# Reordering the last head group's normalisation, the first-batch gate and the TensorE filler around the final projection

A Trainium2 kernel in raw Bass, reviewed for correctness before it was run.

## The reference

~~~python
import numpy as np
import jax
import jax.numpy as jnp
def _softmax(x, axis=-1):
    return jax.nn.softmax(x, axis=axis)
def _gelu(x):
    return jax.nn.gelu(x, approximate=True)
def _silu(x):
    return jax.nn.silu(x)
def _sigmoid(x):
    return jax.nn.sigmoid(x)
def _layernorm(x, axis=-1, eps=1e-05):
    m = jnp.mean(x, axis=axis, keepdims=True)
    v = jnp.var(x, axis=axis, keepdims=True)
    return (x - m) / jnp.sqrt(v + eps)
def _scatter_add(tgt, idx, src, axis=0):
    return tgt.at[idx].add(src)
def _segment_sum(src, seg, n):
    return jax.ops.segment_sum(src, seg, n)
kernel_name = 'mk_xattn_ffn_d2_seqx_r8_25041c'
def setup_inputs(seed: int=0):
    np.random.seed(seed)
    _w = jnp.asarray
    def _rec_inputs():
        import jax
        import jax.numpy as jnp
        _rk = jax.random.key(seed)
        x = -0.0002928 + 1 * jax.random.normal(jax.random.fold_in(_rk, 1), (2, 512, 128), jnp.float32)
        _lenS = 512 - jax.random.randint(jax.random.fold_in(_rk, 7), (2,), 0, max(1, 512 // 4) + 1, jnp.int32)
        _lenS2 = 154 - jax.random.randint(jax.random.fold_in(_rk, 8), (2,), 0, max(1, 154 // 4) + 1, jnp.int32)
        _ctx_1024P = jax.random.normal(jax.random.fold_in(_rk, 11), (2, 16, 128), jnp.float32)
        _ctx_1024c = jax.random.dirichlet(jax.random.fold_in(_rk, 511), 0.3 * jnp.ones((16,), jnp.float32), (2, 154))
        _ctx_1024t = jnp.einsum('bsk,bkd->bsd', _ctx_1024c, _ctx_1024P)
        _ctx_1024t = _ctx_1024t * jax.lax.rsqrt(jnp.mean(jnp.square(_ctx_1024t)) + 1e-12) * 0.953939
        ctx_1024 = -1.39393e-06 + 0.999914 * (_ctx_1024t + 0.3 * jax.random.normal(jax.random.fold_in(_rk, 611), (2, 154, 128), jnp.float32))
        _validS = jnp.arange(512)[None, :] < _lenS[:, None]
        _validS2 = jnp.arange(154)[None, :] < _lenS2[:, None]
        _causal = jnp.tril(jnp.ones((512, 512), dtype=bool))
        mask_BxSxS2_bk0 = jnp.logical_not(jnp.broadcast_to(_validS2[:, None, :], (2, 512, 154)))
        return (x, ctx_1024, mask_BxSxS2_bk0)
    x, ctx_1024, mask_BxSxS2_bk0 = _rec_inputs()
    def _L0_xattn_setup():
        import jax, jax.numpy as jnp
        import numpy as np
        EMBED_DIM = 128
        NUM_HEADS = 16
        HEAD_DIM = EMBED_DIM // NUM_HEADS
        B, T_Q, T_K = (2, 256, 256)
        key = jax.random.key(seed)
        ks = jax.random.split(key, 11)
        s = 1.0 / np.sqrt(EMBED_DIM)
        return {'query': jax.random.normal(ks[0], (B, T_Q, EMBED_DIM), jnp.float32), 'key': jax.random.normal(ks[1], (B, T_K, EMBED_DIM), jnp.float32), 'value': jax.random.normal(ks[2], (B, T_K, EMBED_DIM), jnp.float32), 'Wq': jax.random.normal(ks[3], (EMBED_DIM, EMBED_DIM), jnp.float32) * s, 'bq': jnp.zeros((EMBED_DIM,), jnp.float32), 'Wk': jax.random.normal(ks[4], (EMBED_DIM, EMBED_DIM), jnp.float32) * s, 'bk': jnp.zeros((EMBED_DIM,), jnp.float32), 'Wv': jax.random.normal(ks[5], (EMBED_DIM, EMBED_DIM), jnp.float32) * s, 'bv': jnp.zeros((EMBED_DIM,), jnp.float32), 'Wo': jax.random.normal(ks[6], (EMBED_DIM, EMBED_DIM), jnp.float32) * s, 'bo': jnp.zeros((EMBED_DIM,), jnp.float32)}
    _L0_xattn_all = _L0_xattn_setup()
    _L0_xattn_in = {k: v for k, v in _L0_xattn_all.items() if k in ('Wq', 'bq', 'Wk', 'bk', 'Wv', 'bv', 'Wo', 'bo')}
    del _L0_xattn_all
    def _L0_ffn_setup():
        import jax, jax.numpy as jnp
        import numpy as np
        B, S, D = (4, 512, 128)
        DD = 4 * D
        N_EXPERTS = 8
        CAPACITY = 1.0
        LN_EPS = 1e-05
        key = jax.random.key(seed)
        ks = jax.random.split(key, 8)
        s1 = 1.0 / np.sqrt(D)
        s2 = 1.0 / np.sqrt(DD)
        return {'x': jax.random.normal(ks[0], (B, S, D), jnp.float32), 'gate_w': jax.random.normal(ks[1], (N_EXPERTS, D), jnp.float32) * 0.02, 'ln_w': jnp.ones((D,), jnp.float32), 'ln_b': jnp.zeros((D,), jnp.float32), 'fc1s': jax.random.normal(ks[2], (N_EXPERTS, DD, D), jnp.float32) * s1, 'b1s': jax.random.normal(ks[3], (N_EXPERTS, DD), jnp.float32) * s1, 'fc2s': jax.random.normal(ks[4], (N_EXPERTS, D, DD), jnp.float32) * s2, 'b2s': jax.random.normal(ks[5], (N_EXPERTS, D), jnp.float32) * s2}
    _L0_ffn_all = _L0_ffn_setup()
    _L0_ffn_in = {k: v for k, v in _L0_ffn_all.items() if k in ('gate_w', 'ln_w', 'ln_b', 'fc1s', 'b1s', 'fc2s', 'b2s')}
    del _L0_ffn_all
    def _L1_xattn_setup():
        import jax, jax.numpy as jnp
        import numpy as np
        B, TQ, TK, D, ATTN = (16, 64, 256, 128, 128)
        key = jax.random.key(seed)
        k1, k2, k3, k4 = jax.random.split(key, 4)
        dec_out = jax.random.normal(k1, (B, TQ, D), dtype=jnp.float32)
        enc_out = jax.random.normal(k2, (B, TK, D), dtype=jnp.float32)
        enc_mask = jax.random.randint(k3, (B, TQ, TK), 0, 2) == 1
        W_attn = jax.random.normal(k4, (ATTN, 2 * D), dtype=jnp.float32) * (np.sqrt(6.0) * np.sqrt(6.0 / (2 * D + ATTN)))
        return {'dec_out': dec_out, 'enc_out': enc_out, 'enc_mask': enc_mask, 'W_attn': W_attn}
    _L1_xattn_all = _L1_xattn_setup()
    _L1_xattn_in = {k: v for k, v in _L1_xattn_all.items() if k in ('W_attn',)}
    del _L1_xattn_all
    def _L1_ffn_setup():
        import jax, jax.numpy as jnp
        import numpy as np
        H, I, E, K = (128, 64, 32, 8)
        B, S = (4, 128)
        def silu(x):
            return x * jax.nn.sigmoid(x)
        key = jax.random.key(seed)
        ks = jax.random.split(key, 14)
        def w(k, shape, fan_in):
            return jax.random.normal(k, shape, jnp.float32) / np.float32(np.sqrt(fan_in))
        return {'hidden_states': jax.random.normal(ks[0], (B, S, H), jnp.float32), 'Wr': w(ks[1], (H, E), H), 'br': jnp.zeros((E,), jnp.float32), 'Wg_s': w(ks[2], (H, I), H), 'bg_s': jnp.zeros((I,), jnp.float32), 'Wu_s': w(ks[3], (H, I), H), 'bu_s': jnp.zeros((I,), jnp.float32), 'Wd_s': w(ks[4], (I, H), I), 'bd_s': jnp.zeros((H,), jnp.float32), 'Wg': w(ks[5], (E, H, I), H), 'bg': jnp.zeros((E, I), jnp.float32), 'Wu': w(ks[6], (E, H, I), H), 'bu': jnp.zeros((E, I), jnp.float32), 'Wd': w(ks[7], (E, I, H), I), 'bd': jnp.zeros((E, H), jnp.float32)}
    _L1_ffn_all = _L1_ffn_setup()
    _L1_ffn_in = {k: v for k, v in _L1_ffn_all.items() if k in ('Wr', 'br', 'Wg_s', 'bg_s', 'Wu_s', 'bu_s', 'Wd_s', 'bd_s', 'Wg', 'bg', 'Wu', 'bu', 'Wd', 'bd')}
    del _L1_ffn_all
    return {'x': x, 'ctx_1024': ctx_1024, 'mask_BxSxS2_bk0': mask_BxSxS2_bk0, 'L0_xattn_Wq': _L0_xattn_in['Wq'], 'L0_xattn_bq': _L0_xattn_in['bq'], 'L0_xattn_Wk': _L0_xattn_in['Wk'], 'L0_xattn_bk': _L0_xattn_in['bk'], 'L0_xattn_Wv': _L0_xattn_in['Wv'], 'L0_xattn_bv': _L0_xattn_in['bv'], 'L0_xattn_Wo': _L0_xattn_in['Wo'], 'L0_xattn_bo': _L0_xattn_in['bo'], 'L0_ffn_gate_w': _L0_ffn_in['gate_w'], 'L0_ffn_ln_w': _L0_ffn_in['ln_w'], 'L0_ffn_ln_b': _L0_ffn_in['ln_b'], 'L0_ffn_fc1s': _L0_ffn_in['fc1s'], 'L0_ffn_b1s': _L0_ffn_in['b1s'], 'L0_ffn_fc2s': _L0_ffn_in['fc2s'], 'L0_ffn_b2s': _L0_ffn_in['b2s'], 'L1_xattn_W_attn': _L1_xattn_in['W_attn'], 'L1_ffn_Wr': _L1_ffn_in['Wr'], 'L1_ffn_br': _L1_ffn_in['br'], 'L1_ffn_Wg_s': _L1_ffn_in['Wg_s'], 'L1_ffn_bg_s': _L1_ffn_in['bg_s'], 'L1_ffn_Wu_s': _L1_ffn_in['Wu_s'], 'L1_ffn_bu_s': _L1_ffn_in['bu_s'], 'L1_ffn_Wd_s': _L1_ffn_in['Wd_s'], 'L1_ffn_bd_s': _L1_ffn_in['bd_s'], 'L1_ffn_Wg': _L1_ffn_in['Wg'], 'L1_ffn_bg': _L1_ffn_in['bg'], 'L1_ffn_Wu': _L1_ffn_in['Wu'], 'L1_ffn_bu': _L1_ffn_in['bu'], 'L1_ffn_Wd': _L1_ffn_in['Wd'], 'L1_ffn_bd': _L1_ffn_in['bd']}
def reference(x, ctx_1024, mask_BxSxS2_bk0, L0_xattn_Wq, L0_xattn_bq, L0_xattn_Wk, L0_xattn_bk, L0_xattn_Wv, L0_xattn_bv, L0_xattn_Wo, L0_xattn_bo, L0_ffn_gate_w, L0_ffn_ln_w, L0_ffn_ln_b, L0_ffn_fc1s, L0_ffn_b1s, L0_ffn_fc2s, L0_ffn_b2s, L1_xattn_W_attn, L1_ffn_Wr, L1_ffn_br, L1_ffn_Wg_s, L1_ffn_bg_s, L1_ffn_Wu_s, L1_ffn_bu_s, L1_ffn_Wd_s, L1_ffn_bd_s, L1_ffn_Wg, L1_ffn_bg, L1_ffn_Wu, L1_ffn_bu, L1_ffn_Wd, L1_ffn_bd):
    import jax
    import jax.numpy as jnp
    def _L0_xattn_ref(query, key, value, Wq, bq, Wk, bk, Wv, bv, Wo, bo):
        import jax, jax.numpy as jnp
        import numpy as np
        EMBED_DIM = 128
        NUM_HEADS = 16
        HEAD_DIM = EMBED_DIM // NUM_HEADS
        B, T_Q, T_K = (2, 256, 256)
        b, tq, _ = query.shape
        tk = key.shape[1]
        q = (query @ Wq.T + bq).reshape(b, tq, NUM_HEADS, HEAD_DIM).transpose(0, 2, 1, 3)
        k = (key @ Wk.T + bk).reshape(b, tk, NUM_HEADS, HEAD_DIM).transpose(0, 2, 1, 3)
        v = (value @ Wv.T + bv).reshape(b, tk, NUM_HEADS, HEAD_DIM).transpose(0, 2, 1, 3)
        scores = jnp.einsum('bhqd,bhkd->bhqk', q, k) / np.sqrt(HEAD_DIM)
        attn = jax.nn.softmax(scores, axis=-1)
        attn = jnp.nan_to_num(attn, nan=0.0)
        out = jnp.einsum('bhqk,bhkd->bhqd', attn, v)
        out = out.transpose(0, 2, 1, 3).reshape(b, tq, EMBED_DIM)
        return out @ Wo.T + bo
    def _L0_ffn_ref(x, gate_w, ln_w, ln_b, fc1s, b1s, fc2s, b2s):
        import jax, jax.numpy as jnp
        import numpy as np
        B, S, D = (4, 512, 128)
        DD = 4 * D
        N_EXPERTS = 8
        CAPACITY = 1.0
        LN_EPS = 1e-05
        og_shape = x.shape
        d = og_shape[-1]
        xf = x.reshape(-1, d)
        bs = xf.shape[0]
        n = gate_w.shape[0]
        k = int(bs * CAPACITY) // n
        scores = jax.nn.softmax(xf @ gate_w.T, axis=-1)
        vals, idx = jax.lax.top_k(scores.T, k)
        kept_w = vals.T
        kept_idx = idx.T
        flat_idx = kept_idx.reshape(-1)
        y = xf[flat_idx].reshape(k, n, d)
        mu = y.mean(-1, keepdims=True)
        var = ((y - mu) ** 2).mean(-1, keepdims=True)
        y = (y - mu) * jax.lax.rsqrt(var + LN_EPS) * ln_w + ln_b
        h = jnp.einsum('knd,nfd->knf', y, fc1s) + b1s
        h = jax.nn.gelu(h, approximate=True)
        out = jnp.einsum('knf,ndf->knd', h, fc2s) + b2s
        out = out * kept_w[..., None]
        xf = xf.at[flat_idx].add(out.reshape(k * n, d))
        return xf.reshape(og_shape)
    def _L1_xattn_ref(dec_out, enc_out, enc_mask, W_attn):
        import jax, jax.numpy as jnp
        import numpy as np
        B, TQ, TK, D, ATTN = (16, 64, 256, 128, 128)
        attn = jnp.einsum('bqd,bkd->bqk', dec_out, enc_out)
        attn = jnp.where(enc_mask, -jnp.inf, attn)
        attn = jax.nn.softmax(attn, axis=2)
        context = jnp.einsum('bqk,bkd->bqd', attn, enc_out)
        cat = jnp.concatenate([context, dec_out], axis=2)
        output = jnp.einsum('bqf,af->bqa', cat, W_attn)
        return output
    def _L1_ffn_ref(hidden_states, Wr, br, Wg_s, bg_s, Wu_s, bu_s, Wd_s, bd_s, Wg, bg, Wu, bu, Wd, bd):
        import jax, jax.numpy as jnp
        import numpy as np
        H, I, E, K = (128, 64, 32, 8)
        B, S = (4, 128)
        def silu(x):
            return x * jax.nn.sigmoid(x)
        b, s, h = hidden_states.shape
        T = b * s
        x = hidden_states.reshape(T, h)
        logits = jnp.dot(x.astype(jnp.float32), Wr) + br
        aff = jax.nn.sigmoid(logits)
        top_v, top_i = jax.lax.top_k(aff, K)
        top_w = top_v / (jnp.sum(top_v, axis=-1, keepdims=True) + 1e-09)
        top_w = top_w.astype(hidden_states.dtype)
        e_total = Wr.shape[1]
        w_full = jnp.zeros((T, e_total), hidden_states.dtype)
        w_full = w_full.at[jnp.arange(T)[:, None], top_i].set(top_w)
        shared = jnp.dot(silu(jnp.dot(x, Wg_s) + bg_s) * (jnp.dot(x, Wu_s) + bu_s), Wd_s) + bd_s
        gate = silu(jnp.einsum('th,ehi->eti', x, Wg) + bg[:, None, :])
        up = jnp.einsum('th,ehi->eti', x, Wu) + bu[:, None, :]
        down = jnp.einsum('eti,eih->eth', gate * up, Wd) + bd[:, None, :]
        routed = jnp.einsum('te,eth->th', w_full, down)
        return (shared + routed).reshape(b, s, h)
    x = x + _L0_xattn_ref(_layernorm(x, axis=-1), ctx_1024, ctx_1024, L0_xattn_Wq, L0_xattn_bq, L0_xattn_Wk, L0_xattn_bk, L0_xattn_Wv, L0_xattn_bv, L0_xattn_Wo, L0_xattn_bo)
    x = x + _L0_ffn_ref(_layernorm(x, axis=-1), L0_ffn_gate_w, L0_ffn_ln_w, L0_ffn_ln_b, L0_ffn_fc1s, L0_ffn_b1s, L0_ffn_fc2s, L0_ffn_b2s)
    x = x + _L1_xattn_ref(_layernorm(x, axis=-1), ctx_1024, mask_BxSxS2_bk0, L1_xattn_W_attn)
    x = x + _L1_ffn_ref(_layernorm(x, axis=-1), L1_ffn_Wr, L1_ffn_br, L1_ffn_Wg_s, L1_ffn_bg_s, L1_ffn_Wu_s, L1_ffn_bu_s, L1_ffn_Wd_s, L1_ffn_bd_s, L1_ffn_Wg, L1_ffn_bg, L1_ffn_Wu, L1_ffn_bu, L1_ffn_Wd, L1_ffn_bd)
    return x
_drawn_inputs = setup_inputs
def setup_inputs(seed=0):
    import zlib
    import numpy as np
    out = dict(_drawn_inputs(seed))
    spreads = {'L0_xattn_bq': (0.0, 0.1),
     'L0_xattn_bk': (0.0, 0.8),
     'L0_xattn_bv': (0.0, 0.1),
     'L0_xattn_bo': (0.0, 0.1),
     'L0_ffn_ln_w': (1.0, 0.6),
     'L0_ffn_ln_b': (0.0, 0.8),
     'L1_ffn_br': (0.0, 0.77),
     'L1_ffn_bg_s': (0.0, 0.611),
     'L1_ffn_bu_s': (0.0, 0.786),
     'L1_ffn_bd_s': (0.0, 0.454),
     'L1_ffn_bg': (0.0, 0.8),
     'L1_ffn_bu': (0.0, 0.8),
     'L1_ffn_bd': (0.0, 0.8)}
    factors = {'L0_ffn_b1s': 6.777, 'L0_ffn_b2s': 8.0}
    for name, (base, spread) in spreads.items():
        noise = np.random.default_rng([zlib.crc32(name.encode()), seed]).standard_normal(out[name].shape)
        drawn = base * np.exp(spread * noise) if base else spread * noise
        out[name] = jnp.asarray(drawn.astype(out[name].dtype))
    for name, factor in factors.items():
        out[name] = (out[name] * factor).astype(out[name].dtype)
    return out
~~~

## The kernel before

This version passed the check below.

Parts that the change does not touch are left out, as marked.

~~~python
from contextlib import ExitStack
import numpy as np
import concourse.bass as bass
from concourse import mybir
P = 128
D = 128
B, S = 2, 512
T = B * S // P
TB = T // B
SK = 154
SH = SK // 2
HEADS, DH = 16, 8
HH = HEADS // 2
HALF = HH // 2 * SK
HBLK = -(-HALF // P)
NBLK = 2 * HBLK
SPAN = NBLK // 2 * P + HALF
HW = HH * DH
COMBOS = 2 * B
HQ = HH // 2
QW = HQ * DH
KQ = 3 * QW + HQ
QUADS = 2 * COMBOS
QSLOTS = 6
E0, F0 = 8, 512
FT = F0 // P
CAP = B * S // E0
E1, I1, TOP = 32, 64, 8
PAIRS = E1 // 2 + 1
SPLITS = 5
SIGMOIDS = 2
STEPS = [(u, 0) for u in range(3)]
# ... lines 33 to 36 left out
NSTEP = len(STEPS)
LAST = {b: max(k for k in range(NSTEP) if STEPS[k][1] == b) for b in range(B)}
GW = 3 * P + P
REC = GW + 2
EPS = 1e-5
ORDER = ((3, 4, 1, 0, 2, 8, 5, 9, 6, 7),
# ... lines 43 to 45 left out
ROUNDS = (((0, 0, 0), (1, 1, 3), (2, 0, 5), (3, 1, 8)),
          ((0, 1, 1), (1, 2, 4), (2, 1, 6), (3, 2, 9)),
          ((0, 2, 2), (1, 0, 2), (2, 2, 7), (3, 0, 7)))
ROUND_OF = {blk: r for r, parts in enumerate(ROUNDS) for _, _, blk in parts}
RING = 8
SECOND_PICKS = {0: (0, 2), 1: (2, 5), 2: (5, T)}
VGROUPS = ((0, 4), (4, HBLK))
SHIFTS = [28, 24, 20, 16, 12, 8, 4, 0]
EXACT = 5
MASKED = -3.0e38
NOSLOT = 200.0
# ... lines 57 to 61 left out
ALU = mybir.AluOpType
ACT = mybir.ActivationFunctionType
AX = mybir.AxisListType
PARTS = 6
def maxes(cc, part):
    return part + 1 if cc == 0 else 2 + PARTS * (cc - 1) + part + 1
PACK = {}
# ... lines 69 to 74 left out
NPACK = _at
FIRST = PACK["vmask"][0]
def build(nc, x_d, ctx2_d, mask_d, watt_d, pack_d, rows_d, gate_d, fc1_d, fc2_d, wout_d, wr_d, rec_d,
          bd_d, out_d):
    with ExitStack() as ctx:
        def sb(name, shape, dt=F32):
            return ctx.enter_context(nc.sbuf_tensor(name, shape, dt))
        def sem(name):
            return ctx.enter_context(nc.semaphore(name))
# ... lines 84 to 96 left out
        bank = ctx.enter_context(nc.psum_tensor("bank", [P, 8, 512], F32))
# ... lines 98 to 158 left out
        smax = sb("smax", [P, 2 * TB, QW + HQ])
        osb = sb("osb", [P, S])
        att = sb("att", [P, S])
        attT = sb("attT", [P, S])
# ... lines 163 to 187 left out
        wslot = sb("wslot", [P, E0])
        esel = osb[:, :].bitcast(BF16)
        negmax = sb("negmax", [P, T])
        ssum = sb("ssum", [P, T])
# ... lines 192 to 199 left out
        L = {n: sem("ld_" + n) for n in ("x0", "x1", "ctx2", "watt", "pack", "late", "rows", "gate", "fc1", "fc2", "mask", "wout", "wr", "bd")}
        names = """var_ready rstd_ready consts_ready xn_ready xnT_psum xnT_ready q_psum qhi_ready qlo_ready k_psum
        khi_ready klo_ready k_first expanded v_psum vraw_ready vaug_ready rough_done max_done twice_var twice_ready
        mT_psum mT_ready score_psum exp_done pv_done osb_ready aq_psum att_ready at_psum attT_ready proj_psum xbo_ready
        pad_zero ones_ready sm_filled x1_ready x1T_psum x1T_ready logit_psum lgsub_ready lgexp_ready sc_ready screp_ready srep_psum srep_ready
        count_ready ok_ready nok_psum delta_ready prefix_ready cand_ready thr_psum gteq_ready pre_psum pre_ready slot_ready
        cleared gsum_psum gsum_ready pick_ready yh_ready yhi_ready ylo_ready res_ready gath_psum ygT_ready wrow_psum wrow_ready w_psum w_ready
# ... lines 207 to 213 left out
        Z = {n: sem(n) for n in names}
# ... lines 215 to 257 left out
        def _(pool):
# ... lines 259 to 305 left out
            for b in range(B):
# ... lines 307 to 313 left out
                pool.tensor_tensor(rplus[:, b], onesrow[:, 0:TB], rstd[:, b], ALU.add).then_inc(Z["shift_ready"], 1)
            pool.wait_ge(Z["pv_done"], len(ROUNDS) * COMBOS)
            pool.memset(slotT[:, :].bitcast(F32), 0.0).then_inc(Z["cleared"], 1)
            pool.memset(sm[:, :, :], MASKED).then_inc(Z["sm_filled"], 1)
# ... lines 318 to 349 left out
        def _(dve):
# ... lines 351 to 380 left out
            def norm(src, dst, t0, done):
                center(measure(src, t0), src, dst, t0, done)
            dve.wait_ge(L["x0"], 16)
            norm(x, xn, 0, "xn_ready")
            dve.wait_ge(L["pack"], 16)
            def k_lo(g):
                dve.wait_ge(Z["khi_ready"], g + 1)
                low = kh[2 * QW:3 * QW, g, :, :].rearrange("p b k -> p (b k)")
                dve.scalar_tensor_tensor(low, keys_bank(g)[2 * QW:3 * QW, :], const("bk")[2 * QW:3 * QW, g:g + 1], f32(low),
                                         ALU.add, ALU.subtract).then_inc(Z["klo_ready"], 1)
            def q_lo(cc):
                dve.wait_ge(Z["qhi_ready"], cc + 1)
                low = qs[QW:2 * QW, cc % QSLOTS, :]
                dve.scalar_tensor_tensor(low, bank[QW:2 * QW, 6, :], const("bq")[QW:2 * QW, cc % 4:cc % 4 + 1], f32(low),
                                         ALU.add, ALU.subtract).then_inc(Z["qlo_ready"], 1)
            def maxima(cc, part):
                at = cc // 2 % 2 * TB
                dve.wait_ge(Z["rough_done"], maxes(cc, part))
                if cc == 0:
                    dst = smax[:, 2 * part:2 * part + 2, 0:HQ]
                    src = flat[:, 3 * 512 * part:3 * 512 * part + 2 * HALF].rearrange("p (t h k) -> p t h k", t=2, h=HQ)
                else:
                    pair, kind = divmod(part, 3)
                    at, h0 = at + 2 * pair, cc % 2 * QW
                    if kind < 2:
                        dst = smax[:, at + kind, h0:h0 + 3]
                        src = bank[:, kind, 0:3 * SK].rearrange("p (h k) -> p h k", h=3)
                    else:
                        dst = smax[:, at:at + 2, h0 + 3]
                        src = bank[:, 2, 0:2 * SK].rearrange("p (t k) -> p t k", t=2)
                dve.tensor_reduce(dst, src, AX.X, ALU.max).then_inc(Z["max_done"], 1)
            def normalise(c, part=None):
                g = c % 2
                dve.wait_ge(Z["aq_psum"], c + 1 + (part or 0))
                if c == 2:
                    dve.wait_ge(Z["at_psum"], 1)
                i0, i1 = (0, TB) if part is None else (2 * part, 2 * part + 2)
                turned_ = bank[:, 7 if part is None else (6, 2)[part], i0 * P:i1 * P].rearrange("p (n c) -> p n c", c=32)
                to = att[:, i0 * P:i1 * P].rearrange("p (n g h d) -> p n g h d", g=2, h=2, d=DH)[:, :, g]
                n = 4 * (i1 - i0)
                link(dve.reciprocal(rden[:, 4 * i0:4 * i1, :], turned_[:, :, 2 * DH:2 * DH + 2]))
                dve.tensor_tensor(to, turned_[:, :, 0:2 * DH].rearrange("p n (h d) -> p n h d", h=2),
                                  rden[:, 4 * i0:4 * i1, :, None].broadcast_to([P, n, 2, DH]), ALU.mult)\
                    .then_inc(Z["att_ready"], 1)
            def residual(b, c0=0, c1=S):
                dve.wait_ge(Z["proj_psum"], b + 1 + (c0 > 0))
                dve.wait_ge(Z["xbo_ready"], 1)
                v = x1[:, b * TB:(b + 1) * TB, :].rearrange("p t d -> p (t d)")[:, c0:c1]
                dve.tensor_tensor(v, bank[:, 4 if c0 else 6 + b, c0:c1], v, ALU.add).then_inc(Z["x1_ready"], 1)
            k_lo(0)
            dve.wait_ge(Z["klo_ready"], 1)
            dve.wait_ge(Z["pad_zero"], 3)
            dve.tensor_tensor(*expansion(0)).then_inc(Z["k_first"], 1)
            k_lo(1)
            def logit_bank(b):
                return bank[:, (2, 6)[b], 0:TB * E0].rearrange("p (t e) -> p t e", t=TB)
            def gate_shift(b, n):
                ts, h = slice(b * TB, (b + 1) * TB), (n - 1) % 2
                link(dve.tensor_tensor(lg[:, ts], mv[:, h, :, 0, None].broadcast_to([P, TB, E0]),
                                       gsum[:, None, :].broadcast_to([P, TB, E0]), ALU.mult))
                dve.wait_ge(Z["logit_psum"], b + 1)
                link(dve.tensor_tensor(lg[:, ts], logit_bank(b), lg[:, ts], ALU.add))
                dve.wait_ge(Z["rstd_ready"], n)
                link(dve.tensor_tensor(lg[:, ts], lg[:, ts], rstd[:, h, :, None].broadcast_to([P, TB, E0]), ALU.mult))
                link(dve.tensor_reduce(small[:, 0, ts], lg[:, ts], AX.X, ALU.max))
                dve.tensor_tensor(lg[:, ts], lg[:, ts], small[:, 0, ts, None].broadcast_to([P, TB, E0]), ALU.subtract)\
                    .then_inc(Z["lgsub_ready"], 1)
            def gate_scores(b):
                ts = slice(b * TB, (b + 1) * TB)
                dve.wait_ge(Z["lgexp_ready"], b + 1)
                link(dve.tensor_reduce(small[:, 1, ts], lg[:, ts], AX.X, ALU.add))
                link(dve.reciprocal(small[:, 2, ts], small[:, 1, ts]))
                dve.tensor_tensor(sc[:, ts], lg[:, ts], small[:, 2, ts, None].broadcast_to([P, TB, E0]), ALU.mult)\
                    .then_inc(Z["sc_ready"], 1)
                dve.wait_ge(Z["sc_ready"], b + 1)
# ... lines 456 to 488 left out
            maxima(4, 1)
            q_lo(5)
            maxima(4, 2)
            maxima(4, 3)
            maxima(4, 4)
            maxima(4, 5)
            maxima(5, 0)
            maxima(5, 1)
            maxima(5, 2)
            maxima(5, 3)
            q_lo(6)
            maxima(5, 4)
            maxima(5, 5)
            maxima(6, 0)
            q_lo(7)
            maxima(6, 1)
            maxima(6, 2)
            normalise(0)
            maxima(6, 3)
            maxima(6, 4)
            maxima(6, 5)
            maxima(7, 0)
            maxima(7, 1)
            maxima(7, 2)
            maxima(7, 3)
            maxima(7, 4)
            normalise(1)
            maxima(7, 5)
            dve.wait_ge(L["mask"], 16)
            dve.tensor_scalar(keep[:, :, :], mask[:, :, :], 0.0, None, ALU.is_equal).then_inc(Z["keep_ready"], 1)
            dve.wait_ge(L["late"], 48)
            dve.tensor_copy(trib[:, :], const("tri")).then_inc(Z["consts_ready"], 1)
            dve.tensor_copy(groupb[:, :], const("group")).then_inc(Z["consts_ready"], 1)
            residual(0)
            dve.wait_ge(Z["x1_ready"], 1)
            n = measure(x1, 0, twice=True)
            normalise(2)
            dve.wait_ge(Z["gsum_ready"], 1)
            gate_shift(0, n)
            for part in range(2):
                normalise(COMBOS - 1, part)
            gate_scores(0)
            norms[0] += 1
            n = norms[0]
            for a in range(2):
                residual(1, a * S // 2, (a + 1) * S // 2)
                dve.wait_ge(Z["x1_ready"], 2 + a)
                for i in (2 * a, 2 * a + 1):
                    ins = dve.bn_stats(stats[:, (n - 1) % 2, i, :], x1[:, TB + i, :])
            link(ins)
            aggregate(n, twice=True)
            gate_shift(1, n)
            gate_scores(1)
            dve.wait_ge(Z["srep_ready"], 2)
            for k, shift in enumerate(SHIFTS):
                dve.tensor_scalar(junk[:, :], srep[:, :], const("cand0") if k == 0 else cand[:, :].bitcast(F32),
                                  0.0, ALU.is_ge, ALU.add, accum_out=count[:, :]).then_inc(Z["count_ready"], 1)
                dve.wait_ge(Z["count_ready"], k + 1)
                dve.tensor_scalar(okb[:, :], count[:, :], CAP - 0.5, None, ALU.is_ge).then_inc(Z["ok_ready"], 1)
                jg = const("jg")[:, k:k + 1] if k <= EXACT else None
                if 1 <= k < EXACT:
                    link(dve.tensor_scalar(base[:, :], cand[:, :], jg, None, ALU.add))
                elif k == EXACT:
                    dve.tensor_scalar(prefix[:, :], cand[:, :], jg, None, ALU.add).then_inc(Z["prefix_ready"], 1)
                dve.wait_ge(Z["nok_psum"], k + 1)
                nok = bank[:, 7, 0:1]
                if k < EXACT:
                    dve.tensor_scalar(cand[:, :], nok, float(1 << shift), base[:, :] if k else const("jf")[:, 0:1],
                                      ALU.mult, ALU.add).then_inc(Z["cand_ready"], 1)
                    dve.wait_ge(Z["cand_ready"], k + 1)
                    continue
                last = k + 1 == len(SHIFTS)
                if not last:
                    dve.tensor_scalar(delta[:, 0:1], nok, float(1 << shift), const("jf")[:, k:k + 1], ALU.mult, ALU.add)\
                        .then_inc(Z["delta_ready"], 1)
                dve.tensor_scalar(delta[:, 1:2], nok, -1.0, float(1 << shift), ALU.add, ALU.mult)\
                    .then_inc(Z["delta_ready"], 1)
                dve.wait_ge(Z["delta_ready"], 2 * (k - EXACT) + (1 if last else 2))
                dve.wait_ge(Z["prefix_ready"], k - EXACT + 1)
                if not last:
                    dve.tensor_tensor(cand[:, :], prefix[:, :], delta[:, 0:1], ALU.bitwise_or)\
                        .then_inc(Z["cand_ready"], 1)
                dve.tensor_tensor(prefix[:, :], prefix[:, :], delta[:, 1:2], ALU.bitwise_or)\
                    .then_inc(Z["prefix_ready"], 1)
                if not last:
                    dve.wait_ge(Z["cand_ready"], k + 1)
            dve.wait_ge(Z["thr_psum"], 1)
            link(dve.tensor_copy(thr[:, :], bank[:, 6, 0:P].rearrange("p (e j) -> p e j", e=E0)[:, :, 0]))
            tb = thr[:, None, :].broadcast_to([P, T, E0])
# ... lines 578 to 726 left out
        def _(act):
# ... lines 728 to 746 left out
            def values(b, r):
                if b and r == 0:
                    act.wait_ge(Z["vaug_ready"], 4 * b)
                i0, i1 = VGROUPS[r]
                act.wait_ge(Z["v_psum"], 2 * b + r + 1)
                act.copy(vraw[:, i0:i1, :].rearrange("p i d -> p (i d)"), bank[:, 6, 0:(i1 - i0) * P])\
                    .then_inc(Z["vraw_ready"], 1)
            def minus_max(cc):
# ... lines 755 to 761 left out
            def outputs(c, c0=0, c1=S):
                act.wait_ge(Z["pv_done"], len(ROUNDS) * (c + 1))
                if c:
                    act.wait_ge(Z["aq_psum"], c)
                act.copy(osb[:, c0:c1], bank[:, 5, c0:c1]).then_inc(Z["osb_ready"], 1)
            def center(src, dst, t0, h, done, scale=rstd, plus=shift):
                for i in range(TB):
                    act.activation(dst[:, t0 + i, :], src[:, t0 + i, :], ACT.Identity, bias=plus[:, h, i:i + 1],
                                   scale=scale[:, h, i:i + 1]).then_inc(Z[done], 1)
            def gate_input(b):
                act.wait_ge(Z["x1T_psum"], b + 1)
                act.copy(xnT[:, b * S:(b + 1) * S], bank[:, b, :]).then_inc(Z["x1T_ready"], 1)
            def gate_exp(b):
                act.wait_ge(Z["lgsub_ready"], b + 1)
                v = lg[:, b * TB:(b + 1) * TB, :]
                act.activation(v, v, ACT.Exp).then_inc(Z["lgexp_ready"], 1)
# ... lines 778 to 826 left out
            queries(6)
            exponents(1, 5)
            exponents(1, 6)
            exponents(1, 7)
            exponents(1, 8)
            minus_max(4)
            minus_max(5)
            queries(7)
            exponents(1, 9)
            exponents(2, 0)
            exponents(2, 1)
            exponents(2, 2)
            values(1, 0)
            outputs(1)
            exponents(2, 3)
            exponents(2, 4)
            values(1, 1)
            exponents(2, 5)
            exponents(2, 6)
            exponents(2, 7)
            exponents(2, 8)
            minus_max(6)
            minus_max(7)
            exponents(2, 9)
            exponents(3, 0)
            with_bias(0)
            exponents(3, 1)
            exponents(3, 2)
            exponents(3, 3)
            outputs(2)
            exponents(3, 4)
            exponents(3, 5)
            exponents(3, 6)
            exponents(3, 7)
            exponents(3, 8)
            exponents(3, 9)
            gate_input(0)
            gate_exp(0)
            for c0, c1 in ((0, S // 2), (S // 2, S)):
                outputs(COMBOS - 1, c0, c1)
            for c0, c1 in ((0, S // 2), (S // 2, S)):
                with_bias(1, c0, c1)
            gate_rows(0)
            gate_input(1)
            gate_exp(1)
            gate_rows(1)
            for b in range(B):
                act.wait_ge(Z["twice_ready"], 2 * b + 2)
                act.wait_ge(Z["x1_ready"], 1 + 2 * b)
                center(x1, xn, b * TB, b, "yh_ready", rtwice, shtwice)
            act.wait_ge(Z["cw_psum"], 1)
            act.copy(cwa[:, :, :].rearrange("p b d -> p (b d)"), bank[0:SH, 0, 0:B * D])
            act.copy(cwb[:, :, :].rearrange("p b d -> p (b d)"), bank[0:SH, 0, B * D:2 * B * D])\
                .then_inc(Z["cw_ready"], 1)
            act.wait_ge(Z["yh_ready"], T)
            act.copy(yhi[:, :, :], xn[:, :, :]).then_inc(Z["yhi_ready"], 1)
            act.wait_ge(Z["sc_ready"], 2)
            act.copy(schl[:, :, 0:E0], sc[:, :, :]).then_inc(Z["schi_ready"], 1)
            act.copy(esel[:, :].rearrange("p (e j) -> p e j", e=E0), ident[:, 0:E0, None].broadcast_to([P, E0, P]))\
                .then_inc(Z["esel_ready"], 1)
            for b in range(B):
                act.wait_ge(Z["shift_ready"], 2 * b + 2)
                center(x1, res, b * TB, b, "res_ready", rplus, shift)
            act.wait_ge(Z["warm_done"], 1)
            act.activation(warm[:, :], neghalf[:, 0:1], ACT.Gelu_apprx_tanh).then_inc(Z["warm_done"], 1)
            act.wait_ge(Z["pre_psum"], 1)
            act.copy(pre[:, :, :].rearrange("p t e -> p (t e)"), bank[:, 7, 0:T * E0]).then_inc(Z["pre_ready"], 1)
            for b in range(B):
                act.wait_ge(Z["slotT_psum"], b + 1)
                if b == 0:
                    act.wait_ge(Z["cleared"], 2)
                act.copy(slotT[0:E0, b * S:(b + 1) * S], bank[0:E0, 6 + b, :]).then_inc(Z["slotT_ready"], 1)
            def gathered(g):
                act.wait_ge(Z["gath_psum"], g + 1)
                for c0, c1 in ((0, P), (P, S)):
                    act.activation(ygT[:, g * S + c0:g * S + c1], bank[:, 0, c0:c1], ACT.Identity, bias=const("ln_b"),
                                   scale=const("ln_w")).then_inc(Z["ygT_ready"], 1)
            def gathered_scores(g):
                cs = slice(g * S, (g + 1) * S)
                act.wait_ge(Z["wrow_psum"], g + 1)
                act.copy(wrow[:, cs], bank[0:2 * E0, 1, :]).then_inc(Z["wrow_ready"], 1)
# ... lines 908 to 932 left out
            for b in range(B):
                act.wait_ge(Z["y2T_psum"], b + 1)
                act.copy(xnT[:, b * S:(b + 1) * S], bank[:, 6 + b, :]).then_inc(Z["y2T_ready"], 1)
            def exponents(b, i0, i1):
                act.wait_ge(Z["negmax_ready"], b + 1)
                for t in range(b * TB + i0, b * TB + i1):
                    act.activation(sm[:, t, :], sm[:, t, :], ACT.Exp, bias=negmax[:, t:t + 1],
                                   accum_out=ssum[:, t:t + 1]).then_inc(Z["p1_ready"], 1)
# ... lines 941 to 999 left out
        def _(pe):
            def turn(dst, src, n=P):
                return pe.transpose(dst, src, ident[0:n, 0:n])
            def idle_work(n, to):
                moving = pack[:, PACK["tri"][0]:PACK["group"][1]].bitcast(BF16)
                for _ in range(n):
# ... lines 1006 to 1012 left out
            def take7(sem_, count):
                pe.wait_ge(*free7[0])
                free7[0] = (sem_, count)
            def early_work(n, to):
                for _ in range(n):
                    pe.matmul(bank[:, to, :], onesb[:, :], onesb[:, None, :].broadcast_to([P, 4, P]), start=True, stop=True)
            pe.wait_ge(Z["consts_ready"], 3)
            early_work(14, 7)
            pe.wait_ge(L["ctx2"], 16)
            pe.wait_ge(L["watt"], 16)
# ... lines 1023 to 1030 left out
            def turned(b):
                take6(Z["xnT_ready"], b + 1)
                pe.wait_ge(Z["xn_ready"], TB * (b + 1))
                for i in range(TB):
                    ins = turn(bank[:, 6, i * P:(i + 1) * P], xn[:, b * TB + i, :])
                ins.then_inc(Z["xnT_psum"], 1)
            def queries(cc):
# ... lines 1038 to 1044 left out
            def values(b, r):
                if b == 0 and r == 0:
                    pe.wait_ge(L["late"], 48)
                take6(Z["vraw_ready"], 2 * b + r + 1)
                i0, i1 = VGROUPS[r]
                for i in range(i0, i1):
                    o = (P * i) % SK
                    ins = pe.matmul(bank[:, 6, (i - i0) * D:(i - i0 + 1) * D], ctx2[:, b, o:o + P], wv,
                                    start=True, stop=True)
                ins.then_inc(Z["v_psum"], 1)
# ... lines 1055 to 1079 left out
            def maxima(cc, both=False):
# ... lines 1081 to 1083 left out
                for i in range(TB):
                    ins = turn(bank[0:q1 - q0, 7, i * P:(i + 1) * P], smax[:, cc // 2 % 2 * TB + i, q0:q1])
                ins.then_inc(Z["mT_psum"], 1)
            def scores(c, i):
                n = c * NBLK + i
                q, j = divmod(ORDER[c][i], HBLK)
                cc = 2 * c + q
                if n >= 2:
                    pe.wait_ge(Z["exp_done"], n - 1)
                if all(blk // HBLK != q for blk in ORDER[c][:i]):
                    pe.wait_ge(Z["mT_ready"], cc + 1)
                    pe.wait_ge(Z["qlo_ready"], cc + 1)
                    pe.wait_ge(*((Z["expanded"], cc) if cc else (Z["k_first"], 1)))
                pe.matmul(bank[:, 3 + n % 2, :], ks[0:KQ, cc, j * P:(j + 1) * P], qs[0:KQ, cc % QSLOTS, :],
                          start=True, stop=True).then_inc(Z["score_psum"], 1)
            def attend(c, r):
                b, g = c // 2, c % 2
                if r == 0:
                    pe.wait_ge(Z["vaug_ready"], 4 * (b + 1))
                    pe.wait_ge(Z["ones_ready"], b + 1)
                    if c:
                        pe.wait_ge(Z["osb_ready"], c)
                pe.wait_ge(Z["exp_done"], c * NBLK + max(ORDER[c].index(blk) for _, _, blk in ROUNDS[r]) + 1)
                for j, s, blk in ROUNDS[r]:
                    at = ORDER[c].index(blk)
                    ins = pe.matmul(bank[32 * j:32 * j + 32, 5, :], vaug[:, b, g, 3 * j + s, :],
                                    pT[:, (c * NBLK + at) % RING, :], start=(r == 0), stop=(r == len(ROUNDS) - 1))
                ins.then_inc(Z["pv_done"], 1)
            def out_turned(c):
                take7(Z["att_ready"], c + 1)
                pe.wait_ge(Z["osb_ready"], c + 1)
                for i in range(TB):
                    ins = turn(bank[:, 7, i * P:(i + 1) * P], osb[:, i * P:(i + 1) * P])
                ins.then_inc(Z["aq_psum"], 1)
            def back_turned(b):
                take6(Z["attT_ready"], b + 1)
                pe.wait_ge(Z["att_ready"], 2 * (b + 1))
                for i in range(TB):
                    ins = turn(bank[:, 6, i * P:(i + 1) * P], att[:, i * P:(i + 1) * P])
                ins.then_inc(Z["at_psum"], 1)
            def last_out_turned(part):
                if part == 0:
                    take6(Z["att_ready"], COMBOS)
                else:
                    pe.wait_ge(Z["lgsub_ready"], 1)
                pe.wait_ge(Z["osb_ready"], COMBOS + part)
                for i in (2 * part, 2 * part + 1):
                    ins = turn(bank[:, 2 if part else 6, i * P:(i + 1) * P], osb[:, i * P:(i + 1) * P])
                ins.then_inc(Z["aq_psum"], 1)
            def last_back_turned(part):
                pe.wait_ge(Z["att_ready"], COMBOS + part)
                for i in (2 * part, 2 * part + 1):
                    ins = turn(bank[:, part, i * P:(i + 1) * P], att[:, i * P:(i + 1) * P])
                ins.then_inc(Z["at_psum"], 1)
            def project(b):
                if b == 0:
                    take6(Z["x1_ready"], 1)
                else:
                    pe.wait_ge(Z["mT_ready"], QUADS)
                    pe.wait_ge(Z["att_ready"], COMBOS - 1)
                for i in range(TB):
                    half = b and i >= TB // 2
                    pe.wait_ge(Z["attT_ready"], b + 1 + half)
                    ins = pe.matmul(bank[:, 4 if half else 6 + b, i * P:(i + 1) * P], attT[:, i * P:(i + 1) * P],
                                    wo, start=True, stop=True)
                    if i == TB - 1 or (b and i == TB // 2 - 1):
                        ins.then_inc(Z["proj_psum"], 1)
            def gate_turn(b):
                for i in range(TB):
                    pe.wait_ge(Z["x1_ready"], 1 if b == 0 else 2 + 2 * i // TB)
                    ins = turn(bank[:, b, i * P:(i + 1) * P], x1[:, b * TB + i, :])
                ins.then_inc(Z["x1T_psum"], 1)
            def logits(b):
                pe.wait_ge(L["gate"], 16)
                pe.wait_ge(Z["x1T_ready"], b + 1)
                for i in range(TB):
                    t = b * TB + i
                    ins = pe.matmul(bank[:, (2, 6)[b], i * E0:(i + 1) * E0], xnT[:, t * P:(t + 1) * P], gate[:, :],
                                    start=True, stop=True)
                ins.then_inc(Z["logit_psum"], 1)
            def score_rows(b):
                pe.wait_ge(Z["screp_ready"], b + 1)
                for i in range(TB):
                    ins = turn(bank[:, 3 + b, i * P:(i + 1) * P], screp[:, b * TB + i].rearrange("p e j -> p (e j)"))
                ins.then_inc(Z["srep_psum"], 1)
            turned(0)
            early_work(2, 7)
            queries(0)
            keys(2)
            pe.wait_ge(L["gate"], 16)
            pe.matmul(bank[:, 5, 0:E0], neghalf[:, 0:1].broadcast_to([P, P]), gate[:, :], start=True, stop=True)\
                .then_inc(Z["gsum_psum"], 1)
            early_work(4, 0)
            rough(0, 0)
            keys(3)
            rough(0, 1)
            queries(1)
            pe.wait_ge(Z["max_done"], 1)
            early_work(4, 0)
            maxima(0)
            queries(2)
# ... lines 1185 to 1265 left out
            rough(7, 1)
            values(1, 1)
            rough(7, 2)
            scores(2, 5)
            rough(7, 3)
            rough(7, 4)
            scores(2, 6)
            out_turned(1)
            scores(2, 7)
            rough(7, 5)
            scores(2, 8)
            attend(2, 0)
            maxima(6, both=True)
            scores(2, 9)
            attend(2, 1)
            scores(3, 0)
            back_turned(0)
            scores(3, 1)
            scores(3, 2)
            attend(2, 2)
            scores(3, 3)
            project(0)
            scores(3, 4)
            scores(3, 5)
            attend(3, 0)
            scores(3, 6)
            out_turned(2)
            scores(3, 7)
            scores(3, 8)
            gate_turn(0)
            scores(3, 9)
            attend(3, 1)
            attend(3, 2)
            logits(0)
            pe.wait_ge(Z["consts_ready"], 6)
            for part in range(2):
                last_out_turned(part)
            for part in range(2):
                last_back_turned(part)
            project(1)
            score_rows(0)
            gate_turn(1)
            idle_work(3, 5)
            logits(1)
            idle_work(9, 5)
            score_rows(1)
            pe.wait_ge(L["wout"], 16)
            for b in range(B):
                pe.matmul(bank[0:SH, 0, b * D:(b + 1) * D], ctx2[:, b, 0:SH], wout[:, 0, :], start=True, stop=True)
                ins = pe.matmul(bank[0:SH, 0, (B + b) * D:(B + b + 1) * D], ctx2[:, b, SH:SK], wout[:, 0, :],
                                start=True, stop=True)
            ins.then_inc(Z["cw_psum"], 1)
            pe.wait_ge(Z["consts_ready"], 6)
            pe.wait_ge(Z["x1_ready"], 3)
            for k in range(len(SHIFTS)):
                pe.wait_ge(Z["ok_ready"], k + 1)
                if 1 <= k <= EXACT:
                    pe.wait_ge(Z["cand_ready"], k)
                elif k:
                    pe.wait_ge(Z["delta_ready"], 2 * (k - EXACT))
                pe.matmul(bank[:, 7, 0:1], groupb[:, :], okb[:, :], start=True, stop=True).then_inc(Z["nok_psum"], 1)
                if k + 1 < len(SHIFTS):
                    idle_work(5, 5)
            pe.wait_ge(Z["prefix_ready"], len(SHIFTS) - EXACT + 1)
            turn(bank[:, 6, 0:P], prefix[:, :].bitcast(F32).broadcast_to([P, P])).then_inc(Z["thr_psum"], 1)
            pe.wait_ge(Z["gteq_ready"], 2)
            upto = bank[:, 6, 0:T * E0].rearrange("p (t e) -> p t e", t=T)
            less = bank[:, 7, 0:T * E0].rearrange("p (t e) -> p t e", t=T)
            pe.matmul(bank[:, 7, 0:T * E0], trib[:, :], gteq[:, 0].rearrange("p t e -> p (t e)"), start=True, stop=False)
            for t in range(T):
                ins = pe.matmul(less[:, 0:t + 1, :], minusb[:, :], gteq[:, 0, t, None, :].broadcast_to([P, t + 1, E0]),
                                start=False, stop=(t == T - 1))
            ins.then_inc(Z["pre_psum"], 1)
            pe.matmul(bank[:, 6, 0:T * E0], trib[:, :], gteq[:, 1].rearrange("p t e -> p (t e)"), start=True, stop=False)
            for t in range(T - 1):
                n = T - 1 - t
                pe.matmul(upto[:, t + 1:, :], onesb[:, :], gteq[:, 1, t, None, :].broadcast_to([P, n, E0]),
                          start=False, stop=False)
            for t in range(T):
                ins = pe.matmul(upto, onesb[:, :], gteq[:, 0, t, None, :].broadcast_to([P, T, E0]),
                                start=False, stop=(t == T - 1))
            ins.then_inc(Z["pre_psum"], 1)
            idle_work(6, 5)
            pe.wait_ge(L["fc1"], 16)
            pe.wait_ge(L["fc2"], 16)
            pe.wait_ge(L["rows"], 16)
            pe.wait_ge(Z["slot_ready"], 1)
            for b in range(B):
                for i in range(TB):
                    ins = turn(bank[0:E0, 6 + b, i * P:(i + 1) * P], slot[:, b * TB + i, :])
                ins.then_inc(Z["slotT_psum"], 1)
            pe.wait_ge(Z["ylo_ready"], 1)
# ... lines 1358 to 1436 left out
            for b in range(B):
                pe.wait_ge(Z["scT_ready"], b + 1)
                for i in range(TB):
                    ins = turn(bank[:, b, i * P:(i + 1) * P], xnT[:, (b * TB + i) * P:(b * TB + i + 1) * P])
                ins.then_inc(Z["back_psum"], 1)
            idle_work(12, 5)
            pe.wait_ge(L["wr"], 16)
            tile = lambda b, i: slice((b * TB + i) * P, (b * TB + i + 1) * P)
            def inputs_turned(b):
                for i in range(TB):
                    pe.wait_ge(Z["y2_ready" if b else "y2a_ready"], i + 1)
                    ins = turn(bank[:, 6 + b, i * P:(i + 1) * P], xn[:, b * TB + i, :])
                ins.then_inc(Z["y2T_psum"], 1)
            def cross_scores(b):
# ... lines 1451 to 1460 left out
            def exponents_turned(b):
                for i in range(TB):
                    pe.wait_ge(Z["p1_ready"], TB * b + i + 1)
                    turn(bank[0:SH, b, i * P:(i + 1) * P], sm[:, b * TB + i, 0:SH])
                    ins = turn(bank[0:SH, 3 + 2 * b, i * P:(i + 1) * P], sm[:, b * TB + i, SH:SK])
                ins.then_inc(Z["p1T_psum"], 1)
            def context_part(b):
# ... lines 1468 to 1473 left out
            def ffn_input_turned(b):
                for i in range(TB):
                    pe.wait_ge(Z["y3_ready" if b else "y3a_ready"], i + 1)
                    ins = turn(bank[:, 6 + b, i * P:(i + 1) * P], y0[:, b * TB + i, :])
                ins.then_inc(Z["y3T_psum"], 1)
            def router_logits(b):
# ... lines 1480 to 1487 left out
            def router_turned(b):
                pe.wait_ge(Z["wsel_ready"], b + 1)
                for i in range(TB):
                    ins = turn(bank[0:E1, (4, 7)[b], i * P:(i + 1) * P], wsel[:, b * TB + i, :])
                ins.then_inc(Z["wT_psum"], 1)
            def gate_and_up(k):
# ... lines 1494 to 1535 left out
            def result_turned(b):
                pe.wait_ge(Z["yT_ready"], b + 1)
                for i in range(TB):
                    c = (b * TB + i) * P
                    ins = turn(bank[:, 6 + b, i * P:(i + 1) * P], yT[:, c:c + P])
                ins.then_inc(Z["outT_psum"], 1)
            inputs_turned(0)
# ... lines 1543 to 1551 left out
            context_part(1)
            idle_work(4, 5)
            ffn_input_turned(0)
            router_logits(0)
# ... lines 1556 to 1608 left out
def kernel(**inputs):
# ... lines 1610 to 1657 left out
    args = [nc.dram_tensor(k, v.shape, mybir.dt.from_np(v.dtype), kind="ExternalInput").ap()
            for k, v in arrays.items()]
    out = nc.dram_tensor("out_0", (P, T, D), F32, kind="ExternalOutput").ap()
# ... lines 1661 to 1664 left out
~~~

## The change

The change shortens the tail of the first attention layer. The last head group is normalised before batch 0's gate softmax starts, so the final projection and batch 1's residual come sooner. The second half of the turned output moves to bank 3, which lets the PE drop its wait on `lgsub_ready`. Short runs of dummy matmuls then fill the PE's waits in that stretch, and ScalarE takes the gate steps in the new order.

~~~diff
--- before.py
+++ after.py
@@ -414,9 +414,9 @@
                 dve.wait_ge(Z["aq_psum"], c + 1 + (part or 0))
                 if c == 2:
                     dve.wait_ge(Z["at_psum"], 1)
                 i0, i1 = (0, TB) if part is None else (2 * part, 2 * part + 2)
-                turned_ = bank[:, 7 if part is None else (6, 2)[part], i0 * P:i1 * P].rearrange("p (n c) -> p n c", c=32)
+                turned_ = bank[:, 7 if part is None else (6, 3)[part], i0 * P:i1 * P].rearrange("p (n c) -> p n c", c=32)
                 to = att[:, i0 * P:i1 * P].rearrange("p (n g h d) -> p n g h d", g=2, h=2, d=DH)[:, :, g]
                 n = 4 * (i1 - i0)
                 link(dve.reciprocal(rden[:, 4 * i0:4 * i1, :], turned_[:, :, 2 * DH:2 * DH + 2]))
                 dve.tensor_tensor(to, turned_[:, :, 0:2 * DH].rearrange("p n (h d) -> p n h d", h=2),
@@ -522,13 +522,12 @@
             residual(0)
             dve.wait_ge(Z["x1_ready"], 1)
             n = measure(x1, 0, twice=True)
             normalise(2)
+            for part in range(2):
+                normalise(COMBOS - 1, part)
             dve.wait_ge(Z["gsum_ready"], 1)
             gate_shift(0, n)
-            for part in range(2):
-                normalise(COMBOS - 1, part)
-            gate_scores(0)
             norms[0] += 1
             n = norms[0]
             for a in range(2):
                 residual(1, a * S // 2, (a + 1) * S // 2)
@@ -536,8 +535,9 @@
                 for i in (2 * a, 2 * a + 1):
                     ins = dve.bn_stats(stats[:, (n - 1) % 2, i, :], x1[:, TB + i, :])
             link(ins)
             aggregate(n, twice=True)
+            gate_scores(0)
             gate_shift(1, n)
             gate_scores(1)
             dve.wait_ge(Z["srep_ready"], 2)
             for k, shift in enumerate(SHIFTS):
@@ -860,15 +860,15 @@
             exponents(3, 7)
             exponents(3, 8)
             exponents(3, 9)
             gate_input(0)
-            gate_exp(0)
             for c0, c1 in ((0, S // 2), (S // 2, S)):
                 outputs(COMBOS - 1, c0, c1)
             for c0, c1 in ((0, S // 2), (S // 2, S)):
                 with_bias(1, c0, c1)
+            gate_exp(0)
+            gate_input(1)
             gate_rows(0)
-            gate_input(1)
             gate_exp(1)
             gate_rows(1)
             for b in range(B):
                 act.wait_ge(Z["twice_ready"], 2 * b + 2)
@@ -1123,13 +1123,11 @@
                 ins.then_inc(Z["at_psum"], 1)
             def last_out_turned(part):
                 if part == 0:
                     take6(Z["att_ready"], COMBOS)
-                else:
-                    pe.wait_ge(Z["lgsub_ready"], 1)
                 pe.wait_ge(Z["osb_ready"], COMBOS + part)
                 for i in (2 * part, 2 * part + 1):
-                    ins = turn(bank[:, 2 if part else 6, i * P:(i + 1) * P], osb[:, i * P:(i + 1) * P])
+                    ins = turn(bank[:, 3 if part else 6, i * P:(i + 1) * P], osb[:, i * P:(i + 1) * P])
                 ins.then_inc(Z["aq_psum"], 1)
             def last_back_turned(part):
                 pe.wait_ge(Z["att_ready"], COMBOS + part)
                 for i in (2 * part, 2 * part + 1):
@@ -1299,14 +1297,16 @@
             logits(0)
             pe.wait_ge(Z["consts_ready"], 6)
             for part in range(2):
                 last_out_turned(part)
+            early_work(2, 2)
             for part in range(2):
                 last_back_turned(part)
+            early_work(2, 2)
             project(1)
+            early_work(3, 2)
+            gate_turn(1)
             score_rows(0)
-            gate_turn(1)
-            idle_work(3, 5)
             logits(1)
             idle_work(9, 5)
             score_rows(1)
             pe.wait_ge(L["wout"], 16)
~~~

## The check

The check is the build for the chip, then a run in the instruction-level simulator with its race detector on. The run must end, and the outputs must be finite and agree with the reference within bounds. The ways it can end:

A. it passes
B. a data race: two accesses to the same memory (SBUF, PSUM or DRAM) that nothing orders, a PSUM bank conflict among them
C. a semaphore race: a wait that different increments can meet, or an increment or clear that is not ordered with a wait and can change what the wait sees
D. deadlock or hang: instructions wait on each other for ever, whether the build finds the cycle, the simulator stops, or the run times out
E. NaN or inf turns up in an output or on the way
F. wrong values: finite, but they differ from the reference by more than the check allows
G. a read of memory that was never written or still holds another tile's data, or an access out of bounds
H. the build refuses the kernel: no space, an operand or instruction that the hardware rules do not allow, or a check of the builder such as low-precision accumulation
I. the chip stops the program with an error

## The review, before the run

**Progress of the new order.**
- ACT runs `gate_input(0)`, both `outputs(3)` halves, both `with_bias(1)` halves, `gate_exp(0)`, `gate_input(1)`, `gate_rows(0)`.
- DVE's `normalise(3, part)` needs `aq_psum` 4 and 5. The PE gives these after `osb_ready` 4 and 5, and ACT no longer holds those behind `gate_exp(0)`.
- `residual(1)` needs `proj_psum` 2 and 3, which need `attT_ready` 2 and 3 from ACT.
- `gate_scores(0)` needs `lgexp_ready` 1, which comes after `gate_shift(0)` on DVE and `with_bias(1)` on ACT.
- `gate_turn(1)` needs `x1_ready` 2 and 3, both given before `gate_scores(0)`. `score_rows(0)` now follows it, and `logits(1)` waits for `x1T_ready` 2, given before `gate_rows(0)`.
- No cycle appears in the visible code. The counts of `att_ready` (3, 4, 5), `aq_psum` (3, 4, 5) and `lgsub_ready` are unchanged.

**Bank 3.** Its last score block is `scores(3, 8)`: n = 38, so bank 3 + 38 % 2 = 3. ACT reads that block before `outputs(3)`, and the PE waits for `osb_ready` 5 before turning into bank 3. `score_rows(0)` reuses the bank only after `screp_ready`, which depends on DVE work later than `normalise(3, 1)`. Safe.

**Banks 0, 1, 4, 6.** `last_back_turned(0)` writes bank 0 after `logits(0)` has waited for `x1T_ready` 1, so ACT has finished reading it. `gate_turn(1)` writes bank 1 after `project(1)` has waited for `attT_ready` 3. Bank 4's last scores are consumed before that too. Bank 6 part 0 is read before `att_ready` 4, ahead of `logits(1)`. Safe.

**SBUF.** `mv` and `rstd` use half `(n - 1) % 2`. Batch 0's half is not the one that the later `aggregate` writes. `lg`, `small` and `sc` are sliced by batch, and `rden` is reused in DVE order. Safe.

**Bank 2, the place of least trust.** It still holds batch 0's logits:
- `logits(0)` writes `bank[:, (2, 6)[b], i * E0:(i + 1) * E0]`, columns 0–31 of bank 2, and raises `logit_psum` to 1.
- The only reader is `gate_shift(0, n)`: `dve.tensor_tensor(lg[:, ts], logit_bank(b), lg[:, ts], ALU.add)`.
- In the old order the PE's next write to bank 2 was the part 1 turn, guarded by `pe.wait_ge(Z["lgsub_ready"], 1)`.

The part 1 turn has moved to bank 3 and the guard is gone, yet three new writers of bank 2 stand on the PE: `early_work(2, 2)`, again `early_work(2, 2)`, and `early_work(3, 2)`. Each matmul in them targets `bank[:, to, :]`, all 512 columns, with `start=True`. That covers columns 0–31 and overwrites them instead of adding. `early_work` contains no wait.

Ordering for the first pair: the PE passes `osb_ready` 5, turns part 1, raises `aq_psum` to 5 and issues the two matmuls at once. On that same `aq_psum` 5, DVE begins `normalise(3, 1)`, and only afterwards runs `gate_shift(0)`. Its wait for `logit_psum` 1 was met long before. Nothing makes the PE wait for DVE's read.

The second pair follows `last_back_turned(1)`, which waits for `att_ready` 5. DVE raises that immediately before `gate_shift(0)`, so this does not cover the read either. The three matmuls after `project(1)` wait for `attT_ready` 3, which also comes from `att_ready` 5 through the PE and ACT. `lgsub_ready` is not in that chain.

So seven PE writes are unordered with one DVE read of the same bytes. The PSUM page of the Trainium skill also makes a PE write against a VectorE read of one bank and quadrant a collision.

In likely timing the first pair lands before the read. Every logit would then be a sum of `onesb` products, the same for all eight experts, and the routing would be wrong. The race detector should report the unordered pair before any comparison of values.

Chances: A 2, B 89, C 1, D 2, E 1, F 4, G 0, H 0, I 1.

Forecast: B.

## The result

The version failed with a data race.

~~~text
RaceCondition: Single-core race (core 0)
WRITE(rden) without proper synchronization with prior op READ(rden) which is DVE instruction #106, but this WRITE is only synchronized with DVE instructions through #105.
Prior Instruction I-477 : DVE TensorTensor wait:S[dve_chain]>=9 out=[dt.float32@att_set:[[512, 128], [32, 16], [1, 16]]] in=[dt.float32@bank_set+3584:[[4096, 128], [32, 16], [1, 16]], dt.float32@rden_set:[[32, 128], [1, 32], [0, 8]]] op=AluOpType.mult  update:S[att_ready]++1
Current Instruction I-479 : DVE Reciprocal wait:S[aq_psum]>=4 out=[dt.float32@rden_set:[[32, 128], [1, 16]]] in=[dt.float32@bank_set+3088:[[4096, 128], [32, 8], [1, 2]]]  update:S[dve_chain]++1
~~~

## The repair

A later version passed the same check. Against the failing version:

~~~diff
--- before.py
+++ after.py
@@ -517,18 +517,19 @@
             dve.wait_ge(L["mask"], 16)
             dve.tensor_scalar(keep[:, :, :], mask[:, :, :], 0.0, None, ALU.is_equal).then_inc(Z["keep_ready"], 1)
             dve.wait_ge(L["late"], 48)
             dve.tensor_copy(trib[:, :], const("tri")).then_inc(Z["consts_ready"], 1)
             dve.tensor_copy(groupb[:, :], const("group")).then_inc(Z["consts_ready"], 1)
             residual(0)
             dve.wait_ge(Z["x1_ready"], 1)
             n = measure(x1, 0, twice=True)
             normalise(2)
+            dve.wait_ge(Z["att_ready"], COMBOS - 1)
             for part in range(2):
                 normalise(COMBOS - 1, part)
             dve.wait_ge(Z["gsum_ready"], 1)
             gate_shift(0, n)
             norms[0] += 1
             n = norms[0]
             for a in range(2):
                 residual(1, a * S // 2, (a + 1) * S // 2)
                 dve.wait_ge(Z["x1_ready"], 2 + a)
@@ -1292,24 +1293,25 @@
             scores(3, 8)
             gate_turn(0)
             scores(3, 9)
             attend(3, 1)
             attend(3, 2)
             logits(0)
             pe.wait_ge(Z["consts_ready"], 6)
             for part in range(2):
                 last_out_turned(part)
-            early_work(2, 2)
+            pe.wait_ge(Z["att_ready"], COMBOS - 1)
+            early_work(2, 7)
             for part in range(2):
                 last_back_turned(part)
-            early_work(2, 2)
+            early_work(2, 7)
             project(1)
-            early_work(3, 2)
+            early_work(3, 5)
             gate_turn(1)
             score_rows(0)
             logits(1)
             idle_work(9, 5)
             score_rows(1)
             pe.wait_ge(L["wout"], 16)
             for b in range(B):
                 pe.matmul(bank[0:SH, 0, b * D:(b + 1) * D], ctx2[:, b, 0:SH], wout[:, 0, :], start=True, stop=True)
                 ins = pe.matmul(bank[0:SH, 0, (B + b) * D:(B + b + 1) * D], ctx2[:, b, SH:SK], wout[:, 0, :],
~~~

## Which parts matter

Each of these was run through the same check:

- only the part of the repair at lines 526 to 526 (from `for part in range(2):`) of the failing version: failed with a data race ("PsumBankConflict: PSUM bank conflict (core 0): DVE READ(bank) and the earlier PE WRITE(bank) both use PSUM bank 2, partitions 0-31, and nothing orders them: the earlier instruction is PE instruction #267 and engine DVE is only synchronized with PE instructions through #259. Two engines may not access one 2048-byte PSUM bank within the same 32-partition quadrant at the same time, reads included and whether or not their bytes overlap (here partitions 0-127 on PE and 0-127 on DVE): the bank is one single-ported RAM per partition and the hardware does not ar")
- only the part of the repair at lines 1301 to 1306 (from `early_work(2, 2)`) of the failing version: failed with a data race, as before

## Why

**The reported pair.** The message identifies both instructions by their operands.
- I-477 reads `bank_set+3584`. 3584 = 7 × 512, so this is bank 7, read by an undivided `normalise` call. It takes all 32 words of `rden` and raises `att_ready`. It is the final multiply of `normalise(2)`.
- I-479 is a reciprocal reading `bank_set+3088`. 3088 = 6 × 512 + 16, so this is bank 6 at column `2 * DH`, under `wait:S[aq_psum]>=4`. It is the first operation of `normalise(COMBOS - 1, 0)`. It writes words 0–15 of `rden`, half of what I-477 reads.

**What orders them.** I-477 waits for `dve_chain`, which the `link(...)` around its own reciprocal raises. That proves DVE instructions only through #105. I-477 is #106, and its own completion raises `att_ready` to 3.

I-479 waits for `aq_psum` 4. Before raising it the PE waits for `osb_ready` 4 and for whatever `take6` holds. By analogy with the printed `take7`, that is `project(0)`'s `("x1_ready", 1)`. Neither says that I-477 has finished.

**Why the old order passed.** `gate_shift(0, n)` stood between the two calls. It holds several linked DVE operations, and waiting for one that follows I-477 also covers I-477. Moving the two partial `normalise` calls ahead of it removed that accidental ordering.

**A second fault in the same version.** `logits(0)` leaves batch 0's logits in bank 2, columns 0–31, and `gate_shift(0)` reads them. The change removed `pe.wait_ge(Z["lgsub_ready"], 1)` and added three unguarded `early_work(..., 2)` calls that write the whole bank.

With only the DVE wait added, the run failed with `PsumBankConflict` on bank 2, PE instruction #267 against a DVE read synchronised through #259. The gap of eight fits two matmuls, four turns and two matmuls after `aq_psum` 5. That match is an inference.

**The repair.**
- `dve.wait_ge(Z["att_ready"], COMBOS - 1)` waits for 3, which I-477 raises on completion. It orders the `rden` write after the read for both parts, and parts 0 and 1 use disjoint halves of `rden`. This is a real cure of the missing order. The run with only this line got past the `rden` report.
- `early_work` moved to banks 7 and 5 removes the bank 2 writes. Bank 7 was last read by `normalise(2)`, so the PE's new `pe.wait_ge(Z["att_ready"], COMBOS - 1)` belongs to that move. Bank 5 was last read by ACT's `outputs(3)`, covered by `osb_ready` 5.
- The PE lines alone still failed with a data race, "as before". That PE wait stands after `last_out_turned`, so it cannot hold back `aq_psum` 4 or I-479.

Both parts are needed. Neither partial repair passed, and the version with both did.

**Not settled.** The bodies of `link` and `take6` are left out. The message of the second partial run is not printed, so its identity with the `rden` report is read from "as before". Whether the PE wait is needed once the fillers use bank 7 was not run separately. Moving the fillers off bank 2 without that wait, or restoring an `lgsub_ready` wait before bank 2 is filled, was not run.

## On a chip

For the reported `rden` pair nothing shown settles harm: the Trainium skill's VectorE page measures stale reads for same-engine read-after-write, but not a later write overtaking an earlier read. The bank 2 race can do harm: the skill's PSUM page gives `PSUM_COLLISION` and wrong data for a PE write overlapping a VectorE read. By the code, fillers landing earlier overwrite the logits.

## The review in hindsight

The letter was right, but the forecast rested on a different pair from the one reported first. The bank 2 analysis was sound, and the run with only the DVE wait confirmed that race.

The miss is the line "`rden` is reused in DVE order. Safe." It assumed that program order on one engine orders a write after an earlier read. The printed code warns against leaning on program order, though these cases guard reads after writes: `normalise` wraps its reciprocal in `link(...)` before the multiply on the same engine, `dve.wait_ge(Z["x1_ready"], 1)` follows DVE's own `residual(0)`, and `gate_scores` waits for its own `sc_ready`.

Asking which semaphore carries the end of `normalise(2)`'s multiply would have given `att_ready` 3. The visible path to `aq_psum` 4 does not wait for that value. The diff also showed that the linked operations of `gate_shift(0, n)` no longer stood between the two uses of `rden`.

## What to carry to other kernels

When a call is moved on one engine, list the scratch buffers it shares with its new predecessor and name the completion wait that orders each reuse. Program order on DVE did not order the `rden` write after the read in this check. Operations moved out from between two calls may have carried that order by accident. When a wait is deleted or filler work is aimed at a PSUM bank, find the bank's last reader and the semaphore that proves the read is over. After one race is repaired, expect that another may have stood behind it.
